# A change to a kernel

A Trainium2 kernel in raw Bass. Each change is traced through the code before it is run; then its result is given, and at the end why.

## The inputs

From the reference program:

~~~python
kernel_name = 'mk_rec_standalone_d1_rec_r8_a6f00c'
_drawn_inputs = setup_inputs
def setup_inputs(seed: int=0):
    np.random.seed(seed)
    _w = jnp.asarray
    def _rec_inputs():
        import jax
        import jax.numpy as jnp
        _rk = jax.random.key(seed)
        r_sequence_ids = jax.random.randint(jax.random.fold_in(_rk, 1), (1024, 200), 35, 109962, jnp.int32)
        return r_sequence_ids
    r_sequence_ids = _rec_inputs()
    def _L0_rec_setup():
        import jax, jax.numpy as jnp
        import numpy as np
        N_ITEMS = 12500
        HIDDEN = 512
        BATCH = 64
        SEQ = 200
        key = jax.random.key(seed)
        k1, k2, k3 = jax.random.split(key, 3)
        sequence_ids = jax.random.randint(k1, (BATCH, SEQ), 0, 13750, dtype=jnp.int64 if jax.config.jax_enable_x64 else jnp.int32)
        emb_table = jax.random.normal(k2, (N_ITEMS, HIDDEN), dtype=jnp.float32) * 0.02
        proj_w = jax.random.normal(k3, (HIDDEN, N_ITEMS), dtype=jnp.float32) * 0.02
        proj_b = jnp.zeros((N_ITEMS,), dtype=jnp.float32)
        return {'sequence_ids': sequence_ids, 'emb_table': emb_table, 'proj_w': proj_w, 'proj_b': proj_b}
    _L0_rec_all = _L0_rec_setup()
    _L0_rec_in = {k: v for k, v in _L0_rec_all.items() if k in ('emb_table', 'proj_w', 'proj_b')}
    del _L0_rec_all
    return {'r_sequence_ids': r_sequence_ids, 'L0_rec_emb_table': _L0_rec_in['emb_table'], 'L0_rec_proj_w': _L0_rec_in['proj_w'], 'L0_rec_proj_b': _L0_rec_in['proj_b']}
def setup_inputs(seed=0):
    import zlib
    import numpy as np
    out = dict(_drawn_inputs(seed))
    spreads = {'L0_rec_proj_b': (0.0, 0.1)}
    factors = {'L0_rec_emb_table': 2.918, 'L0_rec_proj_w': 2.914}
    for name, (base, spread) in spreads.items():
        noise = np.random.default_rng([zlib.crc32(name.encode()), seed]).standard_normal(out[name].shape)
        drawn = base * np.exp(spread * noise) if base else spread * noise
        out[name] = jnp.asarray(drawn.astype(out[name].dtype))
    for name, factor in factors.items():
        out[name] = (out[name] * factor).astype(out[name].dtype)
    return out
~~~

## The kernel

This version passes the check below.

~~~python
import concourse.bass as bass
from concourse import mybir
from contextlib import ExitStack
def mean_embedding_projection(nc, ids, table, proj, bias, out, FAST=36,
                              JOIN=(0, 12, 19, 24, 28, 31, 34, 37)):
    F32, F32R = mybir.dt.float32, mybir.dt.float32r
    I32, U32 = mybir.dt.int32, mybir.dt.uint32
    ALU, ACT, AX = mybir.AluOpType, mybir.ActivationFunctionType, mybir.AxisListType
    P = 128
    USERS, SEQ = ids.shape
    ITEMS, HID = table.shape
    TILES = USERS // P
    K = HID // P
    TOP = 8
    BW = 500
    NB = ITEMS // BW
    BACK = 2
    TURNS = TOP // BACK
    LISTED = -(-FAST // TOP) * TOP
    ROUNDS = LISTED // TOP
    RAW, SPLIT, BIAS, ROWS, LISTS, BANKS = 2, 5, 6, 12, 2, 6
    CH = 3
    COLS = FAST * TILES
    GROUP, STAGE = 2, 6
    AGAIN = LISTED - FAST
    MORE = -(-(SEQ - FAST) // TOP)
    KEY_OPS = 4
    SORT_OPS = KEY_OPS + 2 * ROUNDS
    SORT_FIRST, SORT_NEXT = (12, 15, 18, 21, 24), (3, 6, 9, 12, 15)
    SPLIT_FIRST = (2, 5, 8, 11, 14)
    TURN_AHEAD, MEAN_AHEAD, SUM_AHEAD = 2, 5, 6
    assert NB * BW == ITEMS and FAST % ROWS == 0 and ROWS % CH == 0 and STAGE * GROUP * BW >= TILES * SEQ
    assert len(SORT_FIRST) == len(SORT_NEXT) == ROUNDS and len(SPLIT_FIRST) == SPLIT
    start = [max(0, q - (SPLIT - 1)) if t else 0 for t, q in enumerate(JOIN)]
    LOADS = start[-1] + NB
    steps = []
    for q in range(LOADS):
        for t in range(1, TILES):
            if JOIN[t] == q:
                steps += [(x, t, 1) for x in range(start[t], q)]
        here = [t for t in range(TILES) if JOIN[t] <= q < start[t] + NB]
        steps.append((q, here[0], len(here)))
    units = [(q, first + m) for q, first, n in steps for m in range(n)]
    UNITS = len(units)
    assert UNITS == TILES * NB
    first_unit = [min(r for r, (x, _) in enumerate(units) if x == q) for q in range(LOADS)]
    last_unit = [max(r for r, (x, _) in enumerate(units) if x == q) for q in range(LOADS)]
    joined = [min(r for r, (_, x) in enumerate(units) if x == t) for t in range(TILES)]
    stores, at = [], 0
    for q, first, n in steps:
        for m in range(0, n, GROUP):
            stores.append((at + m, q, first + m, min(GROUP, n - m)))
        at += n
    def column_due(c):
        t, j = divmod(c, FAST)
        begin, end = max(0, joined[t - 1] - MEAN_AHEAD + 1), joined[t] - SUM_AHEAD
        return begin + (end - begin) * j // (FAST - 1)
    split_due = [None] * SPLIT + [min(last_unit[q - SPLIT] + 1, first_unit[q] - 1) for q in range(SPLIT, LOADS)]
    w_view = proj.rearrange("(k p) n -> p k n", p=P)
    out_view = out.rearrange("(m p) n -> p m n", p=P)
    ids_view = ids.rearrange("(m p) s -> p m s", p=P)
    bias_view = bias.rearrange("(b n) -> b n", n=BW)
    ctx = ExitStack()
    with ctx:
        def sb(name, shape, dt):
            return ctx.enter_context(nc.sbuf_tensor(name, shape, dt))
        def sem(name):
            return ctx.enter_context(nc.semaphore(name))
        ids_sb = sb("ids_sb", [P, TILES, SEQ], I32)
        shift = sb("shift", [P, SEQ], F32)
        key = sb("key", [P, SEQ], F32)
        top = sb("top", [P, LISTED], F32)
        index = sb("index", [P, LISTS, LISTED], U32)
        count = sb("count", [P, TILES], F32)
        count1 = sb("count1", [P, TILES], F32)
        inv_count = sb("inv_count", [P, TILES], F32)
        limit = sb("limit", [P, MORE], I32)
        over = sb("over", [P, TILES, MORE], F32)
        ones = sb("ones", [P, 1], F32)
        zero = sb("zero", [P, 1], F32)
        hit = sb("hit", [1, TILES, MORE], F32)
        rounds_f = sb("rounds_f", [1, 2 * TILES], F32)
        need = sb("need", [1, 2 * TILES], I32)
        rows = sb("rows", [P, ROWS, HID], F32)
        mean = sb("mean", [P, HID], F32)
        ident = sb("ident", [P, P], F32)
        mean_hi = sb("mean_hi", [P, TILES, K * P], F32R)
        mean_lo = sb("mean_lo", [P, TILES, K * P], F32R)
        fb_key = sb("fb_key", [P, SEQ + AGAIN], F32)
        fb_top = sb("fb_top", [P, TOP], F32)
        fb_index = sb("fb_index", [P, TOP], U32)
        fb_rows = sb("fb_rows", [P, BACK, HID], F32)
        w_raw = sb("w_raw", [P, RAW, K, BW], F32)
        w_hi = sb("w_hi", [P, SPLIT, K, BW], F32R)
        w_lo = sb("w_lo", [P, SPLIT, K, BW], F32R)
        bias_sb = sb("bias_sb", [P, BIAS, BW], F32)
        stage = sb("stage", [P, STAGE, GROUP, BW], F32)
        valid = stage[:].rearrange("p g m n -> p (g m n)")[:, 0:TILES * SEQ].rearrange("p (t s) -> p t s", t=TILES)
        acc = ctx.enter_context(nc.psum_tensor("acc", [P, BANKS, 512], F32))
        turned = ctx.enter_context(nc.psum_tensor("turned", [P, K * P], F32))
        sums = ctx.enter_context(nc.psum_tensor("sums", [P, HID], F32))
        overs = turned[0:1]
        s_ids0 = sem("first_ids_loaded")
        s_ids = sem("ids_loaded")
        s_const = sem("constants_set")
        s_ident = sem("identity_built")
        s_sort = sem("sort_steps")
        s_index = sem("index_ready")
        s_count = sem("count_steps")
        s_overs = sem("overs_summed")
        s_need = sem("needs_ready")
        s_zeroed = sem("groups_zeroed")
        s_rows = [sem(f"rows_gathered{i}") for i in range(ROWS)]
        s_summed = sem("columns_summed")
        s_mean = sem("means_ready")
        s_turned = sem("means_turned")
        s_mean_hi = sem("mean_hi_ready")
        s_mean_lo = sem("mean_lo_ready")
        s_fb = [sem(f"branch_steps{t}") for t in range(TILES)]
        s_fb_go = sem("branch_index_ready")
        s_fb_rows = sem("branch_rows_gathered")
        s_pool_passed = sem("pool_passed")
        s_dve_passed = sem("dve_passed")
        s_raw = [sem(f"w_loaded{i}") for i in range(RAW)]
        s_bias = [sem(f"bias_loaded{i}") for i in range(BIAS)]
        s_w_hi = sem("w_hi_ready")
        s_w_lo = sem("w_lo_ready")
        s_product = sem("products_done")
        s_moved = sem("banks_freed")
        s_stored = [sem(f"stored{i}") for i in range(STAGE)]
        block = ctx.enter_context(nc.Block())
        def further(engine, t):
            return (engine.value_load(need[0:1, t + TILES:t + TILES + 1], min_val=0, max_val=MORE),
                    engine.value_load(need[0:1, t:t + 1], min_val=0, max_val=MORE * TILES))
        @block.sync
        def _(sp):
            def load_w(q):
                if q >= RAW:
                    sp.wait_ge(s_w_lo, q - RAW + 1)
                sp.dma_start(w_raw[:, q % RAW], w_view[:, :, bass.ts(q % NB, BW)]).then_inc(s_raw[q % RAW], 16)
            def load_bias(q):
                if q >= BIAS:
                    sp.wait_ge(s_moved, last_unit[q - BIAS] + 1)
                sp.dma_start(bias_sb[:, q % BIAS],
                             bias_view[q % NB:q % NB + 1].to_broadcast([P, BW])).then_inc(s_bias[q % BIAS], 16)
            def store(g):
                r, q, first, n = stores[g]
                sp.wait_ge(s_moved, r + n)
                sp.dma_start(out_view[:, first:first + n, bass.ts(q % NB, BW)],
                             stage[:, g % STAGE, 0:n]).then_inc(s_stored[g % STAGE], 16)
            sp.dma_start(ids_sb[:, 0], ids_view[:, 0]).then_inc(s_ids0, 16)
            sp.dma_start(ids_sb[:, 1:], ids_view[:, 1:]).then_inc(s_ids, 16)
            for q in range(RAW):
                load_w(q)
            for q in range(BIAS):
                load_bias(q)
            for q in range(RAW, SPLIT + RAW):
                load_w(q)
            for r in range(UNITS):
                for g in range(len(stores)):
                    if stores[g][0] + stores[g][3] - 1 == r:
                        store(g)
                for q in range(SPLIT + RAW, LOADS):
                    if split_due[q - RAW] == r:
                        load_w(q)
                for q in range(BIAS, LOADS):
                    if last_unit[q - BIAS] == r:
                        load_bias(q)
            for i in range(STAGE):
                sp.wait_ge(s_stored[i], 16 * len(range(i, len(stores), STAGE)))
        @block.gpsimd
        def _(pool):
            def alone():
                pool.sem_inc(s_pool_passed, 1)
            pool.memset(ident[:], 0.0).then_inc(s_ident, 1)
            pool.wait_ge(s_ident, 1)
            pool.affine_select(out=ident[:], in_=ident[:], compare_op=ALU.not_equal, fill=1.0, base=0,
                               pattern=[[-1, P]], channel_multiplier=1).then_inc(s_ident, 1)
            pool.iota(limit[:], pattern=[[TOP, MORE]], base=FAST, channel_multiplier=0).then_inc(s_ident, 1)
            def gather(dst, column):
                return pool.indirect_dma_start(
                    out=dst, out_offset=None, in_=table,
                    in_offset=bass.IndirectOffsetOnAxis(ap=column, axis=0),
                    bounds_check=ITEMS - 1, oob_is_err=False)
            for t in range(TILES):
                for j in range(FAST):
                    c = FAST * t + j
                    if j % TOP == 0:
                        pool.wait_ge(s_index, ROUNDS * t + j // TOP + 1)
                    if c % CH == 0:
                        pool.wait_ge(s_zeroed, c // CH + 1)
                        alone()
                    elif j % TOP == 0:
                        alone()
                    gather(rows[:, c % ROWS], index[:, t % LISTS, j:j + 1]).then_inc(s_rows[c % ROWS], 16)
                pool.wait_ge(s_need, 1)
                rounds, rounds_before = further(pool, t)
                with pool.If(rounds > 0):
                    with pool.Fori(0, rounds) as r:
                        for turn in range(TURNS):
                            pool.wait_ge(s_fb_go, TURNS * (rounds_before + r) + (turn + 1))
                            alone()
                            for c in range(BACK):
                                gather(fb_rows[:, c], fb_index[:, BACK * turn + c:BACK * turn + c + 1]).then_inc(
                                    s_fb_rows, 16)
        @block.scalar
        def _(act):
            def clear(g):
                c = CH * g
                if c >= ROWS:
                    act.wait_ge(s_summed, c - ROWS + CH)
                nc.scalar.activation(rows[:, c % ROWS:c % ROWS + CH].rearrange("p c d -> p (c d)"),
                                     zero[:, 0:1].to_broadcast([P, CH * HID]), ACT.Copy).then_inc(s_zeroed, 1)
            def w_high(q):
                if q >= SPLIT:
                    act.wait_ge(s_product, last_unit[q - SPLIT] + 1)
                act.wait_ge(s_raw[q % RAW], 16 * (q // RAW + 1))
                nc.scalar.activation(w_hi[:, q % SPLIT], w_raw[:, q % RAW], ACT.Copy).then_inc(s_w_hi, 1)
            def mean_high(t):
                act.wait_ge(s_turned, t + 1)
                nc.scalar.activation(mean_hi[:, t], turned[:], ACT.Copy).then_inc(s_mean_hi, 1)
            act.wait_ge(s_const, 1)
            ring = ROWS // CH
            for g in range(ring):
                clear(g)
            w_high(0)
            w_high(1)
            for g in range(FAST // CH):
                clear(g + ring)
                if 2 + g < SPLIT:
                    w_high(2 + g)
            mean_high(0)
            for r in range(UNITS):
                for q in range(SPLIT, LOADS):
                    if split_due[q] == r + 1:
                        w_high(q)
                for g in range(FAST // CH, COLS // CH - ring):
                    if column_due(CH * g + CH - 1) == r:
                        clear(g + ring)
                if r + TURN_AHEAD + 1 in joined[1:]:
                    mean_high(joined.index(r + TURN_AHEAD + 1))
        @block.vector
        def _(dve):
            def alone():
                dve.sem_inc(s_dve_passed, 1)
            def keys(dst, t, step, at):
                dve.tensor_scalar(shift[:], ids_sb[:, t], 0.0, float(ITEMS), ALU.is_lt, ALU.mult).then_inc(step, 1)
                dve.wait_ge(step, at + 1)
                dve.tensor_tensor(dst, shift[:], ids_sb[:, t], ALU.add).then_inc(step, 1)
                dve.wait_ge(step, at + 2)
                dve.tensor_scalar(dst, dst, 0.0, -1.0, ALU.max, ALU.mult).then_inc(step, 1)
                dve.wait_ge(step, at + 3)
                dve.tensor_scalar(dst, dst, float(ITEMS), 0.0, ALU.add, ALU.max).then_inc(step, 1)
                dve.wait_ge(step, at + 4)
            def sort(t, r):
                at = SORT_OPS * t
                if r == 0:
                    keys(key[:], t, s_sort, at)
                eight = top[:, TOP * r:TOP * (r + 1)]
                dve.max(eight, key[:]).then_inc(s_sort, 1)
                dve.wait_ge(s_sort, at + KEY_OPS + 2 * r + 1)
                dve.tensor_scalar(index[:, t % LISTS, TOP * r:TOP * (r + 1)], eight, -1.0, float(ITEMS),
                                  ALU.mult, ALU.add).then_inc(s_index, 1)
                dve.match_replace(key[:], eight, key[:], -1.0).then_inc(s_sort, 1)
                dve.wait_ge(s_sort, at + KEY_OPS + 2 * r + 2)
            def add_further(t):
                rounds, rounds_before = further(dve, t)
                with dve.If(rounds > 0):
                    keys(fb_key[:, 0:SEQ], t, s_fb[t], 0)
                    at = KEY_OPS
                    for r in range(ROUNDS):
                        dve.max(fb_top[:], fb_key[:, 0:SEQ]).then_inc(s_fb[t], 1)
                        dve.wait_ge(s_fb[t], at + 2 * r + 1)
                        dve.match_replace(fb_key[:, 0:SEQ], fb_top[:], fb_key[:, 0:SEQ], -1.0).then_inc(s_fb[t], 1)
                        dve.wait_ge(s_fb[t], at + 2 * r + 2)
                    at += 2 * ROUNDS + 1
                    dve.tensor_copy(fb_key[:, SEQ:], fb_top[:, TOP - AGAIN:]).then_inc(s_fb[t], 1)
                    dve.wait_ge(s_fb[t], at)
                    per_round = 2 * TURNS + 2
                    with dve.Fori(0, rounds) as r:
                        step = per_round * r + at
                        dve.max(fb_top[:], fb_key[:]).then_inc(s_fb[t], 1)
                        dve.wait_ge(s_fb[t], step + 1)
                        alone()
                        dve.match_replace(fb_key[:], fb_top[:], fb_key[:], -1.0).then_inc(s_fb[t], 1)
                        dve.tensor_scalar(fb_index[:], fb_top[:], -1.0, float(ITEMS), ALU.mult, ALU.add)
                        for turn in range(TURNS):
                            dve.memset(fb_rows[:], 0.0).then_inc(s_fb_go, 1)
                            done = TURNS * (rounds_before + r) + (turn + 1)
                            dve.wait_ge(s_fb_rows, 16 * BACK * done)
                            for c in range(BACK):
                                dve.tensor_tensor(sums[:], sums[:], fb_rows[:, c], ALU.add).then_inc(s_fb[t], 1)
                                dve.wait_ge(s_fb[t], step + (2 + BACK * turn + c + 1))
                            alone()
            def add_column(c):
                t, j = divmod(c, FAST)
                dve.wait_ge(s_rows[c % ROWS], 16 * (c // ROWS + 1))
                if j == 0:
                    if t:
                        dve.wait_ge(s_mean, t)
                    dve.tensor_copy(sums[:], rows[:, c % ROWS]).then_inc(s_summed, 1)
                else:
                    dve.wait_ge(s_summed, c)
                    dve.tensor_tensor(sums[:], sums[:], rows[:, c % ROWS], ALU.add).then_inc(s_summed, 1)
            def mean_of(t):
                dve.wait_ge(s_summed, FAST * (t + 1))
                add_further(t)
                if t:
                    dve.wait_ge(s_turned, t)
                dve.tensor_scalar(mean[:], sums[:], inv_count[:, t:t + 1], None, ALU.mult).then_inc(s_mean, 1)
            def mean_low(t):
                dve.wait_ge(s_mean_hi, t + 1)
                dve.tensor_tensor(mean_lo[:, t], turned[:], mean_hi[:, t].bitcast(F32), ALU.subtract).then_inc(
                    s_mean_lo, 1)
            def w_low(q):
                dve.wait_ge(s_w_hi, q + 1)
                dve.tensor_tensor(w_lo[:, q % SPLIT], w_raw[:, q % RAW], w_hi[:, q % SPLIT].bitcast(F32),
                                  ALU.subtract).then_inc(s_w_lo, 1)
            def move_out(r):
                q, _ = units[r]
                g = max(x for x in range(len(stores)) if stores[x][0] <= r)
                if r == first_unit[q]:
                    dve.wait_ge(s_bias[q % BIAS], 16 * (q // BIAS + 1))
                if r == stores[g][0] and g >= STAGE:
                    dve.wait_ge(s_stored[g % STAGE], 16 * (g // STAGE))
                dve.wait_ge(s_product, r + 1)
                dve.tensor_tensor(stage[:, g % STAGE, r - stores[g][0]], acc[:, r % BANKS, 0:BW],
                                  bias_sb[:, q % BIAS], ALU.add).then_inc(s_moved, 1)
            dve.memset(zero[:], 0.0).then_inc(s_const, 1)
            dve.memset(ones[:], 1.0).then_inc(s_const, 1)
            dve.wait_ge(s_ids0, 16)
            for r in range(ROUNDS):
                sort(0, r)
            dve.wait_ge(s_ids, 16)
            dve.tensor_scalar(valid, ids_sb[:], float(ITEMS), None, ALU.is_lt).then_inc(s_count, 1)
            dve.wait_ge(s_count, 1)
            dve.tensor_reduce(count[:], valid, AX.X, ALU.add).then_inc(s_count, 1)
            dve.wait_ge(s_count, 2)
            dve.wait_ge(s_ident, 3)
            dve.tensor_tensor(over[:], count[:].rearrange("p (t o) -> p t o", o=1).to_broadcast([P, TILES, MORE]),
                              limit[:].rearrange("p (o r) -> p o r", o=1).to_broadcast([P, TILES, MORE]),
                              ALU.is_gt).then_inc(s_count, 1)
            dve.tensor_scalar(count1[:], count[:], 1.0, None, ALU.max).then_inc(s_count, 1)
            dve.wait_ge(s_count, 4)
            dve.reciprocal(inv_count[:], count1[:]).then_inc(s_count, 1)
            for c in range(FAST):
                add_column(c)
                if c == 3:
                    dve.wait_ge(s_count, 5)
                    dve.wait_ge(s_overs, 1)
                    dve.tensor_scalar(hit[:].rearrange("o t r -> o (t r)"), overs[0:1, 0:TILES * MORE], 1.0, None,
                                      ALU.min).then_inc(s_count, 1)
                    dve.wait_ge(s_count, 6)
                    dve.memset(rounds_f[:, 0:1], 0.0)
                    for t in range(1, TILES):
                        dve.tensor_reduce(rounds_f[:, t:t + 1], hit[:, 0:t].rearrange("o t r -> o (t r)"), AX.X, ALU.add)
                    dve.tensor_reduce(rounds_f[:, TILES:], hit[:], AX.X, ALU.add).then_inc(s_count, 1)
                    dve.wait_ge(s_count, 7)
                    dve.tensor_copy(need[:], rounds_f[:]).then_inc(s_need, 1)
                    dve.wait_ge(s_need, 1)
                if c in SPLIT_FIRST:
                    w_low(SPLIT_FIRST.index(c))
                if c in SORT_FIRST:
                    sort(1, SORT_FIRST.index(c))
            mean_of(0)
            mean_low(0)
            for r in range(UNITS):
                move_out(r)
                for q in range(SPLIT, LOADS):
                    if split_due[q] == r:
                        w_low(q)
                for c in range(FAST, COLS):
                    if column_due(c) == r:
                        add_column(c)
                        t, j = divmod(c, FAST)
                        if j in SORT_NEXT and t + 1 < TILES:
                            sort(t + 1, SORT_NEXT.index(j))
                if r + MEAN_AHEAD in joined[1:]:
                    mean_of(joined.index(r + MEAN_AHEAD))
                if r + TURN_AHEAD + 1 in joined[1:]:
                    mean_low(joined.index(r + TURN_AHEAD + 1))
        @block.tensor
        def _(pe):
            def turn(t):
                pe.wait_ge(s_mean, t + 1)
                if t:
                    pe.wait_ge(s_mean_lo, t)
                for k in range(K):
                    last = nc.tensor.transpose(turned[:, k * P:(k + 1) * P], mean[:, k * P:(k + 1) * P], ident[:])
                last.then_inc(s_turned, 1)
            pe.wait_ge(s_count, 3)
            pe.wait_ge(s_const, 2)
            nc.tensor.matmul(overs[0:1, 0:TILES * MORE], ones[:], over[:].rearrange("p t r -> p (t r)"),
                             start=True, stop=True).then_inc(s_overs, 1)
            pe.wait_ge(s_ident, 2)
            pe.wait_ge(s_need, 1)
            turn(0)
            for r in range(UNITS):
                q, t = units[r]
                if r + TURN_AHEAD in joined[1:]:
                    turn(joined.index(r + TURN_AHEAD))
                if r == joined[t]:
                    pe.wait_ge(s_mean_lo, t + 1)
                if r == first_unit[q]:
                    pe.wait_ge(s_w_lo, q + 1)
                if r >= BANKS:
                    pe.wait_ge(s_moved, r - BANKS + 1)
                bank = acc[:, r % BANKS, 0:BW]
                for k in range(K):
                    hi, lo = (x[:, t, k * P:(k + 1) * P] for x in (mean_hi, mean_lo))
                    high, low = (x[:, q % SPLIT, k] for x in (w_hi, w_lo))
                    nc.tensor.matmul(bank, hi, high, start=k == 0, stop=False)
                    nc.tensor.matmul(bank, hi, low, start=False, stop=False)
                    last = nc.tensor.matmul(bank, lo, high, start=False, stop=k == K - 1)
                last.then_inc(s_product, 1)
_INS = ["r_sequence_ids", "L0_rec_emb_table", "L0_rec_proj_w", "L0_rec_proj_b"]
def kernel(**inputs):
    import numpy as _np
    import concourse.bacc as _bacc
    from concourse import mybir as _mybir
    from concourse.bass_utils import run_bass_kernel_spmd as _run
    nc = _bacc.Bacc("TRN2", target_bir_lowering=False, num_devices=1)
    arrays, args = {}, []
    for name in _INS:
        a = _np.ascontiguousarray(inputs[name])
        arrays[f"in_{name}_dram"] = a
        args.append(nc.dram_tensor(f"in_{name}_dram", a.shape, _mybir.dt.from_np(a.dtype), kind="ExternalInput").ap())
    shape = (arrays["in_r_sequence_ids_dram"].shape[0], arrays["in_L0_rec_proj_w_dram"].shape[1])
    args.append(nc.dram_tensor("out_0_dram", shape, _mybir.dt.float32, kind="ExternalOutput").ap())
    mean_embedding_projection(nc, *args)
    r = _run(nc, [arrays], core_ids=[0])
    return r.results[0]["out_0_dram"]
~~~

## The check

Each version is built for the chip and then run in the instruction-level simulator with its race detector on. The run must end, and the outputs must be finite and agree with the reference within bounds. A version can fail by a data race, a semaphore race, a deadlock, NaN or inf, wrong values, a read of memory that it has not written, or a refusal by the build. The simulator fills memory that was never written with NaN and refuses most reads of bytes that still belong to an earlier tile. The race detector takes semaphore waits and drains, with what follows from them, as order. Queue order serves between TensorE's matmuls and transposes, except in the row-tile case below; on another engine it does not order a compute instruction's write after an earlier compute instruction's read, whatever the distance. It also counts as data races, when nothing orders them, two engines on one PSUM bank and 32-partition quadrant, reads included; two matmuls from different row tiles of one tiling mode into one bank and quadrant; and two Pool instructions in which different Q7 cores both read or both write the same 16 partitions, the cores being counted from each operand's start partition. A wait on an engine's compute instruction covers its earlier compute instructions. Most reads of SBUF or PSUM bytes last written under another tensor's name are refused, padding included.

## Change 1, to the kernel above

~~~diff
--- before.py
+++ after.py
@@ -1,9 +1,9 @@
 import concourse.bass as bass
 from concourse import mybir
 from contextlib import ExitStack
-def mean_embedding_projection(nc, ids, table, proj, bias, out, FAST=36,
-                              JOIN=(0, 12, 19, 24, 28, 31, 34, 37)):
-    F32, F32R = mybir.dt.float32, mybir.dt.float32r
+def mean_embedding_projection(nc, ids, table, proj, bias, out, FAST=26,
+                              JOIN=(0, 11, 16, 20, 23, 25, 27, 29)):
+    F32, F32R, BF16 = mybir.dt.float32, mybir.dt.float32r, mybir.dt.bfloat16
     I32, U32 = mybir.dt.int32, mybir.dt.uint32
     ALU, ACT, AX = mybir.AluOpType, mybir.ActivationFunctionType, mybir.AxisListType
     P = 128
@@ -16,21 +16,25 @@
     NB = ITEMS // BW
     BACK = 2
     TURNS = TOP // BACK
+    ROUNDS = 5
+    SORTED = ROUNDS * TOP
+    REST = SORTED - FAST
+    REST_AT = 18
     LISTED = -(-FAST // TOP) * TOP
-    ROUNDS = LISTED // TOP
-    RAW, SPLIT, BIAS, ROWS, LISTS, BANKS = 2, 5, 6, 12, 2, 6
-    CH = 3
+    RAW, SPLIT, BIAS, ROWS, LISTS, BANKS = 2, 5, 4, 12, 2, 6
+    CH = 2
     COLS = FAST * TILES
     GROUP, STAGE = 2, 6
     AGAIN = LISTED - FAST
     MORE = -(-(SEQ - FAST) // TOP)
     KEY_OPS = 4
     SORT_OPS = KEY_OPS + 2 * ROUNDS
-    SORT_FIRST, SORT_NEXT = (12, 15, 18, 21, 24), (3, 6, 9, 12, 15)
-    SPLIT_FIRST = (2, 5, 8, 11, 14)
-    TURN_AHEAD, MEAN_AHEAD, SUM_AHEAD = 2, 5, 6
-    assert NB * BW == ITEMS and FAST % ROWS == 0 and ROWS % CH == 0 and STAGE * GROUP * BW >= TILES * SEQ
-    assert len(SORT_FIRST) == len(SORT_NEXT) == ROUNDS and len(SPLIT_FIRST) == SPLIT
+    SORT_NEXT, SELECT_NEXT, LIST_NEXT, SLOTS_NEXT = (1, 3, 5, 7, 9), 11, 16, 21
+    SPLIT_FIRST = (0, 2, 4, 7, 10)
+    TURN_AHEAD, MEAN_AHEAD, REST_AHEAD, SUM_AHEAD = 2, 4, 5, 6
+    VALUES, PLACE, TOTALS, BEFORE = P, P + REST, 2 * P, 2 * P + 2 * TILES
+    assert NB * BW == ITEMS and FAST % CH == 0 and ROWS % CH == 0 and STAGE * GROUP * BW >= TILES * SEQ
+    assert len(SORT_NEXT) == ROUNDS and len(SPLIT_FIRST) == SPLIT and PLACE < TOTALS
     start = [max(0, q - (SPLIT - 1)) if t else 0 for t, q in enumerate(JOIN)]
     LOADS = start[-1] + NB
     steps = []
@@ -69,8 +73,8 @@
         ids_sb = sb("ids_sb", [P, TILES, SEQ], I32)
         shift = sb("shift", [P, SEQ], F32)
         key = sb("key", [P, SEQ], F32)
-        top = sb("top", [P, LISTED], F32)
-        index = sb("index", [P, LISTS, LISTED], U32)
+        top = sb("top", [P, SORTED], F32)
+        index = sb("index", [P, LISTS, SORTED], U32)
         count = sb("count", [P, TILES], F32)
         count1 = sb("count1", [P, TILES], F32)
         inv_count = sb("inv_count", [P, TILES], F32)
@@ -81,6 +85,27 @@
         hit = sb("hit", [1, TILES, MORE], F32)
         rounds_f = sb("rounds_f", [1, 2 * TILES], F32)
         need = sb("need", [1, 2 * TILES], I32)
+        many = sb("many", [P, 2 * TILES], BF16)
+        fits = sb("fits", [P, TILES], F32)
+        misses = sb("misses", [P, TILES], F32)
+        rest = sb("rest", [P, TILES], BF16)
+        before = sb("before", [P, TILES], F32)
+        through = sb("through", [P, TILES], F32)
+        ones_b = sb("ones_b", [P, P], BF16)
+        earlier = sb("earlier", [P, P], BF16)
+        slot_row = sb("slot_row", [P, P], I32)
+        slot_col = sb("slot_col", [P, 1], I32)
+        slots = sb("slots", [P, P], F32)
+        own_slot = sb("own_slot", [P, 1], F32)
+        below = sb("below", [P, P], F32)
+        select = sb("select", [P, P], F32)
+        placed = sb("placed", [P, LISTS, P], F32)
+        rank = sb("rank", [P, 1], F32)
+        chosen = sb("chosen", [P, REST], F32)
+        value = sb("value", [P, 1], F32)
+        rest_index = sb("rest_index", [P, LISTS], U32)
+        rest_rows = sb("rest_rows", [P, HID], F32)
+        rest_mean = sb("rest_mean", [P, HID], F32)
         rows = sb("rows", [P, ROWS, HID], F32)
         mean = sb("mean", [P, HID], F32)
         ident = sb("ident", [P, P], F32)
@@ -99,13 +124,24 @@
         acc = ctx.enter_context(nc.psum_tensor("acc", [P, BANKS, 512], F32))
         turned = ctx.enter_context(nc.psum_tensor("turned", [P, K * P], F32))
         sums = ctx.enter_context(nc.psum_tensor("sums", [P, HID], F32))
-        overs = turned[0:1]
+        overs = sums[0:1]
         s_ids0 = sem("first_ids_loaded")
         s_ids = sem("ids_loaded")
         s_const = sem("constants_set")
         s_ident = sem("identity_built")
         s_sort = sem("sort_steps")
         s_index = sem("index_ready")
+        s_totals = sem("totals_summed")
+        s_before = sem("places_summed")
+        s_select = sem("select_steps")
+        s_listed = sem("rests_listed")
+        s_placed = sem("places_ready")
+        s_slot = sem("slot_steps")
+        s_rest_index = sem("rest_index_ready")
+        s_rest_zeroed = sem("rest_rows_zeroed")
+        s_rest_rows = sem("rest_rows_gathered")
+        s_rest = sem("rests_summed")
+        s_rest_mean = sem("rest_means_ready")
         s_count = sem("count_steps")
         s_overs = sem("overs_summed")
         s_need = sem("needs_ready")
@@ -177,6 +213,12 @@
             pool.affine_select(out=ident[:], in_=ident[:], compare_op=ALU.not_equal, fill=1.0, base=0,
                                pattern=[[-1, P]], channel_multiplier=1).then_inc(s_ident, 1)
             pool.iota(limit[:], pattern=[[TOP, MORE]], base=FAST, channel_multiplier=0).then_inc(s_ident, 1)
+            pool.iota(slot_row[:], pattern=[[1, P]], base=0, channel_multiplier=0).then_inc(s_ident, 1)
+            pool.iota(slot_col[:], pattern=[[1, 1]], base=0, channel_multiplier=1).then_inc(s_ident, 1)
+            pool.memset(ones_b[:], 1.0).then_inc(s_ident, 1)
+            pool.wait_ge(s_ident, 6)
+            pool.affine_select(out=earlier[:], in_=ones_b[:], compare_op=ALU.is_ge, fill=0.0, base=-1,
+                               pattern=[[1, P]], channel_multiplier=-1).then_inc(s_ident, 1)
             def gather(dst, column):
                 return pool.indirect_dma_start(
                     out=dst, out_offset=None, in_=table,
@@ -185,6 +227,11 @@
             for t in range(TILES):
                 for j in range(FAST):
                     c = FAST * t + j
+                    if j == REST_AT:
+                        pool.wait_ge(s_rest_index, t + 1)
+                        pool.wait_ge(s_rest_zeroed, t + 1)
+                        alone()
+                        gather(rest_rows[:], rest_index[:, t % LISTS:t % LISTS + 1]).then_inc(s_rest_rows, 16)
                     if j % TOP == 0:
                         pool.wait_ge(s_index, ROUNDS * t + j // TOP + 1)
                     if c % CH == 0:
@@ -219,21 +266,45 @@
             def mean_high(t):
                 act.wait_ge(s_turned, t + 1)
                 nc.scalar.activation(mean_hi[:, t], turned[:], ACT.Copy).then_inc(s_mean_hi, 1)
+            def clear_rest(t):
+                if t:
+                    act.wait_ge(s_rest, t)
+                nc.scalar.activation(rest_rows[:], zero[:, 0:1].to_broadcast([P, HID]), ACT.Copy).then_inc(s_rest_zeroed, 1)
+            def place(t):
+                act.wait_ge(s_listed, t + 1)
+                nc.scalar.activation(placed[:, t % LISTS], turned[:, 0:P], ACT.Copy).then_inc(s_placed, 1)
+            def rest_share(t):
+                act.wait_ge(s_rest, t + 1)
+                nc.scalar.activation(rest_mean[:], turned[:], ACT.Copy,
+                                     scale=inv_count[:, t:t + 1]).then_inc(s_rest_mean, 1)
             act.wait_ge(s_const, 1)
             ring = ROWS // CH
             for g in range(ring):
                 clear(g)
+            clear_rest(0)
             w_high(0)
+            place(0)
             w_high(1)
             for g in range(FAST // CH):
                 clear(g + ring)
-                if 2 + g < SPLIT:
-                    w_high(2 + g)
+                if 1 <= g < SPLIT - 1:
+                    w_high(1 + g)
+            place(1)
+            rest_share(0)
+            clear_rest(1)
             mean_high(0)
             for r in range(UNITS):
                 for q in range(SPLIT, LOADS):
                     if split_due[q] == r + 1:
                         w_high(q)
+                for t in range(1, TILES - 1):
+                    if column_due(FAST * t + LIST_NEXT) + 1 == r:
+                        place(t + 1)
+                if r + REST_AHEAD + 1 in joined[1:]:
+                    t = joined.index(r + REST_AHEAD + 1)
+                    rest_share(t)
+                    if t + 1 < TILES:
+                        clear_rest(t + 1)
                 for g in range(FAST // CH, COLS // CH - ring):
                     if column_due(CH * g + CH - 1) == r:
                         clear(g + ring)
@@ -268,12 +339,12 @@
                 with dve.If(rounds > 0):
                     keys(fb_key[:, 0:SEQ], t, s_fb[t], 0)
                     at = KEY_OPS
-                    for r in range(ROUNDS):
+                    for r in range(LISTED // TOP):
                         dve.max(fb_top[:], fb_key[:, 0:SEQ]).then_inc(s_fb[t], 1)
                         dve.wait_ge(s_fb[t], at + 2 * r + 1)
                         dve.match_replace(fb_key[:, 0:SEQ], fb_top[:], fb_key[:, 0:SEQ], -1.0).then_inc(s_fb[t], 1)
                         dve.wait_ge(s_fb[t], at + 2 * r + 2)
-                    at += 2 * ROUNDS + 1
+                    at += 2 * (LISTED // TOP) + 1
                     dve.tensor_copy(fb_key[:, SEQ:], fb_top[:, TOP - AGAIN:]).then_inc(s_fb[t], 1)
                     dve.wait_ge(s_fb[t], at)
                     per_round = 2 * TURNS + 2
@@ -302,12 +373,32 @@
                 else:
                     dve.wait_ge(s_summed, c)
                     dve.tensor_tensor(sums[:], sums[:], rows[:, c % ROWS], ALU.add).then_inc(s_summed, 1)
+            def choose(t):
+                if t:
+                    dve.wait_ge(s_listed, t)
+                dve.tensor_scalar(below[:], slots[:], through[:, t:t + 1], None, ALU.is_lt).then_inc(s_select, 1)
+                dve.wait_ge(s_select, 2 * t + 1)
+                dve.scalar_tensor_tensor(select[:], slots[:], before[:, t:t + 1], below[:], ALU.is_ge,
+                                         ALU.mult).then_inc(s_select, 1)
+            def fill_slots(t):
+                dve.wait_ge(s_listed, t + 1)
+                dve.tensor_scalar(rank[:], turned[:, PLACE:PLACE + 1], -1.0, own_slot[:], ALU.mult, ALU.add).then_inc(s_slot, 1)
+                dve.wait_ge(s_slot, 3 * t + 1)
+                dve.scalar_tensor_tensor(chosen[:], slots[:, 0:REST], rank[:], turned[:, VALUES:VALUES + REST],
+                                         ALU.is_equal, ALU.mult).then_inc(s_slot, 1)
+                dve.wait_ge(s_slot, 3 * t + 2)
+                dve.tensor_reduce(value[:], chosen[:], AX.X, ALU.add).then_inc(s_slot, 1)
+                dve.wait_ge(s_slot, 3 * t + 3)
+                dve.tensor_scalar(rest_index[:, t % LISTS:t % LISTS + 1], value[:], -1.0, float(ITEMS),
+                                  ALU.mult, ALU.add).then_inc(s_rest_index, 1)
             def mean_of(t):
                 dve.wait_ge(s_summed, FAST * (t + 1))
                 add_further(t)
                 if t:
                     dve.wait_ge(s_turned, t)
-                dve.tensor_scalar(mean[:], sums[:], inv_count[:, t:t + 1], None, ALU.mult).then_inc(s_mean, 1)
+                dve.wait_ge(s_rest_mean, t + 1)
+                dve.scalar_tensor_tensor(mean[:], sums[:], inv_count[:, t:t + 1], rest_mean[:], ALU.mult,
+                                         ALU.add).then_inc(s_mean, 1)
             def mean_low(t):
                 dve.wait_ge(s_mean_hi, t + 1)
                 dve.tensor_tensor(mean_lo[:, t], turned[:], mean_hi[:, t].bitcast(F32), ALU.subtract).then_inc(
@@ -336,32 +427,55 @@
             dve.wait_ge(s_count, 1)
             dve.tensor_reduce(count[:], valid, AX.X, ALU.add).then_inc(s_count, 1)
             dve.wait_ge(s_count, 2)
-            dve.wait_ge(s_ident, 3)
+            dve.tensor_scalar(many[:, 0:TILES], count[:], -float(FAST), 0.0, ALU.add, ALU.max).then_inc(s_count, 1)
+            dve.tensor_scalar(many[:, TILES:], count[:], float(SORTED), None, ALU.is_gt).then_inc(s_count, 1)
+            dve.tensor_scalar(count1[:], count[:], 1.0, None, ALU.max).then_inc(s_count, 1)
+            dve.wait_ge(s_ident, 7)
             dve.tensor_tensor(over[:], count[:].rearrange("p (t o) -> p t o", o=1).to_broadcast([P, TILES, MORE]),
                               limit[:].rearrange("p (o r) -> p o r", o=1).to_broadcast([P, TILES, MORE]),
                               ALU.is_gt).then_inc(s_count, 1)
-            dve.tensor_scalar(count1[:], count[:], 1.0, None, ALU.max).then_inc(s_count, 1)
-            dve.wait_ge(s_count, 4)
+            dve.tensor_copy(slots[:], slot_row[:])
+            dve.tensor_copy(own_slot[:], slot_col[:])
+            dve.wait_ge(s_count, 5)
             dve.reciprocal(inv_count[:], count1[:]).then_inc(s_count, 1)
+            dve.wait_ge(s_totals, 1)
+            dve.tensor_scalar(misses[:], turned[:, TOTALS + TILES:TOTALS + 2 * TILES], 0.5, None, ALU.is_lt).then_inc(s_count, 1)
+            dve.wait_ge(s_count, 8)
+            dve.scalar_tensor_tensor(fits[:], turned[:, TOTALS:TOTALS + TILES], P + 0.5, misses[:], ALU.is_lt,
+                                     ALU.mult).then_inc(s_count, 1)
+            dve.wait_ge(s_count, 9)
+            dve.tensor_tensor(rest[:], many[:, 0:TILES], fits[:], ALU.mult).then_inc(s_count, 1)
+            dve.tensor_scalar(misses[:], fits[:], -1.0, 1.0, ALU.mult, ALU.add).then_inc(s_count, 1)
+            dve.wait_ge(s_overs, 1)
+            dve.tensor_scalar(hit[:].rearrange("o t r -> o (t r)"), overs[0:1, 0:TILES * MORE], 1.0, None,
+                              ALU.min).then_inc(s_count, 1)
+            dve.wait_ge(s_before, 1)
+            dve.tensor_copy(before[:], turned[:, BEFORE:BEFORE + TILES]).then_inc(s_count, 1)
+            dve.wait_ge(s_count, 13)
+            dve.tensor_tensor(through[:], before[:], rest[:], ALU.add).then_inc(s_count, 1)
+            dve.wait_ge(s_count, 14)
+            choose(0)
+            dve.tensor_tensor(hit[:], hit[:], misses[0:1].rearrange("o (t r) -> o t r", r=1).to_broadcast([1, TILES, MORE]),
+                              ALU.mult).then_inc(s_count, 1)
+            fill_slots(0)
             for c in range(FAST):
                 add_column(c)
-                if c == 3:
-                    dve.wait_ge(s_count, 5)
-                    dve.wait_ge(s_overs, 1)
-                    dve.tensor_scalar(hit[:].rearrange("o t r -> o (t r)"), overs[0:1, 0:TILES * MORE], 1.0, None,
-                                      ALU.min).then_inc(s_count, 1)
-                    dve.wait_ge(s_count, 6)
+                if c in SPLIT_FIRST:
+                    w_low(SPLIT_FIRST.index(c))
+                if c == 1:
+                    dve.wait_ge(s_count, 15)
                     dve.memset(rounds_f[:, 0:1], 0.0)
                     for t in range(1, TILES):
                         dve.tensor_reduce(rounds_f[:, t:t + 1], hit[:, 0:t].rearrange("o t r -> o (t r)"), AX.X, ALU.add)
                     dve.tensor_reduce(rounds_f[:, TILES:], hit[:], AX.X, ALU.add).then_inc(s_count, 1)
-                    dve.wait_ge(s_count, 7)
+                    dve.wait_ge(s_count, 16)
                     dve.tensor_copy(need[:], rounds_f[:]).then_inc(s_need, 1)
                     dve.wait_ge(s_need, 1)
-                if c in SPLIT_FIRST:
-                    w_low(SPLIT_FIRST.index(c))
-                if c in SORT_FIRST:
-                    sort(1, SORT_FIRST.index(c))
+                if c - 8 in SORT_NEXT:
+                    sort(1, SORT_NEXT.index(c - 8))
+                if c == SLOTS_NEXT:
+                    choose(1)
+            fill_slots(1)
             mean_of(0)
             mean_low(0)
             for r in range(UNITS):
@@ -373,8 +487,13 @@
                     if column_due(c) == r:
                         add_column(c)
                         t, j = divmod(c, FAST)
-                        if j in SORT_NEXT and t + 1 < TILES:
-                            sort(t + 1, SORT_NEXT.index(j))
+                        if t + 1 < TILES:
+                            if j in SORT_NEXT:
+                                sort(t + 1, SORT_NEXT.index(j))
+                            if j == SELECT_NEXT:
+                                choose(t + 1)
+                            if j == SLOTS_NEXT:
+                                fill_slots(t + 1)
                 if r + MEAN_AHEAD in joined[1:]:
                     mean_of(joined.index(r + MEAN_AHEAD))
                 if r + TURN_AHEAD + 1 in joined[1:]:
@@ -388,15 +507,44 @@
                 for k in range(K):
                     last = nc.tensor.transpose(turned[:, k * P:(k + 1) * P], mean[:, k * P:(k + 1) * P], ident[:])
                 last.then_inc(s_turned, 1)
-            pe.wait_ge(s_count, 3)
+            def list_rest(t):
+                pe.wait_ge(s_select, 2 * t + 2)
+                if t == 1:
+                    pe.wait_ge(s_placed, t)
+                    pe.wait_ge(s_rest_index, t)
+                if t > 1:
+                    pe.wait_ge(s_mean_lo, t - 1)
+                nc.tensor.transpose(turned[:, 0:P], select[:], ident[:])
+                nc.tensor.matmul(turned[:, VALUES:VALUES + REST], select[:], top[:, FAST:SORTED], start=True, stop=True)
+                nc.tensor.matmul(turned[:, PLACE:PLACE + 1], select[:], before[:, t:t + 1],
+                                 start=True, stop=True).then_inc(s_listed, 1)
+            def sum_rest(t):
+                pe.wait_ge(s_rest_rows, 16 * (t + 1))
+                pe.wait_ge(s_placed, min(t + 2, TILES))
+                pe.wait_ge(s_rest_index, min(t + 2, TILES))
+                if t + 1 == TILES:
+                    pe.wait_ge(s_mean_lo, t)
+                nc.tensor.matmul(turned[:], placed[:, t % LISTS], rest_rows[:], start=True, stop=True).then_inc(s_rest, 1)
+            pe.wait_ge(s_count, 6)
             pe.wait_ge(s_const, 2)
+            pe.wait_ge(s_ident, 7)
+            nc.tensor.matmul(turned[:, TOTALS:TOTALS + 2 * TILES], ones_b[:], many[:], start=True, stop=True).then_inc(s_totals, 1)
             nc.tensor.matmul(overs[0:1, 0:TILES * MORE], ones[:], over[:].rearrange("p t r -> p (t r)"),
                              start=True, stop=True).then_inc(s_overs, 1)
-            pe.wait_ge(s_ident, 2)
-            pe.wait_ge(s_need, 1)
+            pe.wait_ge(s_count, 10)
+            nc.tensor.matmul(turned[:, BEFORE:BEFORE + TILES], earlier[:], rest[:], start=True, stop=True).then_inc(s_before, 1)
+            pe.wait_ge(s_count, 14)
+            list_rest(0)
+            list_rest(1)
+            sum_rest(0)
             turn(0)
             for r in range(UNITS):
                 q, t = units[r]
+                for x in range(1, TILES - 1):
+                    if column_due(FAST * x + LIST_NEXT) + 1 == r:
+                        list_rest(x + 1)
+                if r + REST_AHEAD in joined[1:]:
+                    sum_rest(joined.index(r + REST_AHEAD))
                 if r + TURN_AHEAD in joined[1:]:
                     turn(joined.index(r + TURN_AHEAD))
                 if r == joined[t]:
~~~

### Trace

1. The diff, in order:
- Constants: FAST 36→26, new JOIN, five sort rounds of 8, so SORTED=40 and REST=14, BIAS 6→4, CH 3→2, `VALUES, PLACE, TOTALS, BEFORE` = 128, 142, 256, 272.
- SBUF: `top` and `index` stay at 40; new small tensors, `placed`, `rest_rows`, `rest_mean`.
- PSUM: `overs` moves from `turned` to `sums`; `turned` gains several uses.
- Semaphores: eleven added, among them `s_listed`, `s_placed`, `s_slot`, `s_rest_index`.
- Pool: two iotas, a memset, a select into `earlier`, and one rest gather per tile at j=18.
- ACT: `clear_rest`, `place`, `rest_share`.
- DVE: the branch's round count becomes LISTED//TOP=4; `choose`, `fill_slots`, a new `mean_of`, longer count setup.
- PE: totals, before, `list_rest`, `sum_rest`.

2. Space, in bytes per partition. `w_hi`+`w_lo`+`w_raw` = 40000+40000+16000 = 96000. `bias_sb` 8000 and `stage` 24000 give 128000. `rows` 24576, `mean` 2048, `ident` 512 give 155136. `mean_hi`+`mean_lo` 32768 give 187904. Branch buffers 824+64+4096 give 192888. `ids_sb`, `shift`, `key` 8000 give 200888. `top`+`index` 480, `over`+`hit`+`limit`+need pair 1624 and the count group 104 give 203096. New: about 176 of [P,TILES] tensors, 512 bf16 matrices, 2048 for four 128-wide ones, `placed` 1024, `rest_rows`+`rest_mean` 4096, about 80 small. The total is about 211032 against about 208 KiB. Padding the few small tensors costs some hundreds of bytes, so it fits.

3. Operands. `many` holds at most 200-26=174, exact in bf16. `chosen` takes SBUF `slots` and PSUM `turned`: one PSUM tensor input, which the Trainium skill's PSUM page permits. `fits` and `rank` also take one. The matmuls write fp32 and stay in one 2 KiB bank. VALUES 128..141, PLACE 142, TOTALS 256..271 and BEFORE 272..279 do not overlap. Asserts: 26%2=0, 12%2=0, 142<256, 12000≥1600. These close.

4. `s_count` values: valid 1, reduce 2, many 3 and 4, count1 5, over 6, reciprocal 7, misses 8, fits 9, rest 10, misses again 11, hit 12, before 13, through 14, hit·misses 15, totals of rounds 16. PE waits 6 before the totals matmul, 10 before `earlier`, 14 before `list_rest(0)`. DVE's reads of TOTALS are finished at 9, and the PE write of BEFORE waits for 10, so the bank is handed over in order. `dve.wait_ge(s_count, 14)` covers the second `misses` and `hit` before their product. Closed.

5. `ident` steps: memset 1, select 2, limit 3, rows 4, col 5, ones_b 6, earlier 7. DVE and PE wait for 7 before using them. `overs` in `sums`: the matmul is waited by `s_overs`, and the first `sums` copy follows on DVE, after `s_listed` and the hit read is complete (`s_count` 14). Closed.

6. Does sorting the next tile overwrite `top` while PE reads it? `list_rest(0)` reads `top[:, FAST:SORTED]`; DVE passes `dve.wait_ge(s_listed, t + 1)` in `fill_slots(0)` before `sort(1,0)` at c=9. For tile 1, `fill_slots(1)` precedes the sorts of tile 2. Later tiles have SLOTS_NEXT=21 before the next tile's j=1. Closed.

7. Can the start deadlock? `list_rest(0)` needs `s_select` 2 from `choose(0)`, then `fill_slots(0)` proceeds. Pool's j=18 gather needs `s_rest_index` 1 and `s_rest_zeroed` 1, both early. `list_rest(1)` needs `choose(1)` at c=21. `sum_rest(0)` needs `s_placed` 2 and `s_rest_index` 2; `fill_slots(1)` comes after the column loop, before `mean_of(0)`. The last ACT group, clear(18), waits `s_summed` 36-12+2=26, met by column 25. Then `place(1)`, `rest_share(0)`, `mean_high(0)` follow. No cycle.

8. Now the bank `turned` after `list_rest(t)`. It is [P, 512] fp32, exactly one bank over all four quadrants. Its final matmul raises `s_listed`. Two engines act on that same increment:
ACT: `act.wait_ge(s_listed, t + 1)` then `activation(placed[:, t % LISTS], turned[:, 0:P], ACT.Copy)`.
DVE: `dve.wait_ge(s_listed, t + 1)` then `dve.tensor_scalar(rank[:], turned[:, PLACE:PLACE + 1], ...)` and later `turned[:, VALUES:VALUES + REST]`.
Is one ordered after the other? For t=0 ACT runs `clear_rest(0)`, `w_high(0)`, `place(0)`: its waits are `s_const`, `s_raw[0]`, `s_listed` ≥1. None comes from `fill_slots`. DVE reaches `fill_slots(0)` after `choose(0)` and the hit product; its waits are `s_listed` ≥1 and its own `s_slot`. Nothing in DVE waits on `s_placed`; its waiters are PE's `list_rest(1)` and `sum_rest`. Nothing in ACT waits on `s_slot` or `s_rest_index` before `place(0)`. So both reads are unordered.

9. Do disjoint columns help? Columns 0..127 against 128..142 lie in one bank and the same quadrants. The Trainium skill's PSUM page says ScalarE-read with VectorE-read of one bank × quadrant collides even at disjoint columns, and the check counts reads. The older pair escaped through a chain: `mean_low` waits on `s_mean_hi`, raised by ACT's read. The new pair has no such link, so the suspicion stands.

10. Remaining places. PE is protected: `list_rest(1)` waits `s_placed` 1 and `s_rest_index` 1, and `sum_rest` waits both. `rest_share` reads after `s_rest`, and DVE touches `turned` only after a later turn. `clear_rest(t)` waits `s_rest` t before overwriting `rest_rows`. `placed[0]` is rewritten for tile 2 only after `s_listed` 3, behind `sum_rest(0)` on PE. No other fault seen.

11. Weighing: shapes, space, counts and progress hold. The unordered ACT and DVE reads of the `turned` bank after `list_rest(0)` exist on every schedule and come before any output. The forecast is a data race by PSUM bank conflict, between `place(0)` and `fill_slots(0)`.

Verdict before the run: it fails with a data race (chance of passing: 5 in 100).

### Result

The version failed with a data race.

~~~text
PsumBankConflict: PSUM bank conflict (core 0): Activation READ(turned) and the earlier DVE READ(turned) both use PSUM bank 6, partitions 0-31, and nothing orders them: the earlier instruction is DVE instruction #41 and engine Activation is only synchronized with DVE instructions through #39.
Prior Instruction I-2512 : DVE TensorScalarPtr wait:S[rests_listed]>=1 out=[dt.float32@rank_set:[[1, 128], [1, 1]]] in=[dt.float32@turned_set+142:[[512, 128], [1, 1]], -1, dt.float32@own_slot_set:[[1, 128], [1, 1]]] op0=AluOpType.mult reverse0=False op1=AluOpType.add reverse1=False apply_transpose=False is_tensor_scalar_addr=False is_scalar_tensor_tensor=False is_tensor_tensor_scan=False negate_second_output=False  update:S[slot_steps]++1
Current Instruction I-2041 : ACT Activation wait:S[rests_listed]>=1 out=[dt.float32@placed_set:[[256, 128], [1, 128]]] in=[dt.float32@turned_set:[[512, 128], [1, 128]], 0, 1, 0] func=ActivationFunctionType.Copy  update:S[places_ready]++1
~~~

## Trying a fix

Steps 8 and 9 of the trace found this. The prior instruction is the `rank` read of `turned_set+142`; the current one is `place`'s copy, both waiting `S[rests_listed]>=1`. ACT knows DVE only through #39, and the read is #41. The repair must order this pair for every tile.

~~~diff
--- before.py
+++ after.py
@@ -383,4 +383,5 @@
             def fill_slots(t):
                 dve.wait_ge(s_listed, t + 1)
+                dve.wait_ge(s_placed, t + 1)
                 dve.tensor_scalar(rank[:], turned[:, PLACE:PLACE + 1], -1.0, own_slot[:], ALU.mult, ALU.add).then_inc(s_slot, 1)
                 dve.wait_ge(s_slot, 3 * t + 1)
~~~

Each `fill_slots(t)` now reads `turned` after `place(t)` has finished. No count or space changes. The risk is a deadlock. `place(0)` needs no slot result, and `place(1)` follows clears met by column 25. For tile 2, ACT places in step 4, before that step's clears, and DVE fills in step 4 after column 21. Later tiles place before the filling step. A second, hidden race is the main doubt left. Chance of passing: 80 in 100.

The patched version passed the check.

The run confirms that the added wait closes the race and that no deadlock or second fault shows in the simulator; the patched version was not run on a chip. The patch cures the fault: every `fill_slots(t)` reads `turned` after `place(t)`'s copy. It gives up the overlap of that copy with DVE's slot steps. A wait in `place` on DVE's last `turned` read would order the pair too.

## Why change 1 failed

The deciding rule is the check's: two engines on one PSUM bank and quadrant race, reads included, unless waits order them. On a chip, where the reads overlap (not run), the Trainium skill's PSUM page reports `PSUM_COLLISION` for this pairing, disjoint columns included, and wrong data in colliding reads, with a smaller share wrong where the footprint is small. Before the change, `mean_low`'s wait on `s_mean_hi` ordered the two engines' reads of each tile's transposed mean in `turned`.

The trace in hindsight. Steps 8 and 9 decided it, and both hold: step 8 found two readers released by `s_listed` with no wait between them, and step 9 applied the bank rule to disjoint columns. One figure is false: step 3 writes 12000≥1600, but `STAGE * GROUP * BW` is 6·2·500 = 6000, and the assert still holds. The space sum recounts to 211032 bytes and the `s_count` ladder to 16. The patched version keeps the sizes, the branch and the other new handovers, so in the simulator its pass settles the doubts closed in steps 2 to 7 and 10.

To carry over. When one matmul's semaphore releases both a ScalarE and a VectorE reader of the same PSUM bank and quadrant, check that waits, direct or through a chain, put one engine's reads after the other's last read, even where their columns are disjoint and neither writes.
